# A change to a kernel

A Trainium2 kernel in raw Bass. Each change is traced through the code before it is run; then its result is given, and at the end why.

## The inputs

From the reference program:

~~~python
kernel_name = 'mk_sandwich_d1_jaxref_r4_0d2776'
~~~

The reference program's inputs, by name, type and shape:

~~~text
L0_attn_hidden_states: float32 [1, 2048, 1024]
L0_attn_Wq: float32 [1024, 1024]
L0_attn_Wk: float32 [1024, 1024]
L0_attn_Wv: float32 [1024, 1024]
L0_attn_Wo: float32 [1024, 1024]
L0_ffn_gate_codes: int32 [2752, 1024]
L0_ffn_gate_scales: float32 [2752, 16]
L0_ffn_up_codes: int32 [2752, 1024]
L0_ffn_up_scales: float32 [2752, 16]
L0_ffn_down_codes: int32 [1024, 2752]
L0_ffn_down_scales: float32 [1024, 43]
~~~

## The kernel

This version passes the check below. Parts that the changes do not touch are left out, as marked.

~~~python
from contextlib import ExitStack
import numpy as np
import concourse.bass as bass
from concourse import mybir
from concourse.alu_op_type import AluOpType as ALU
F32 = mybir.dt.float32
F16 = mybir.dt.float16
BF16 = mybir.dt.bfloat16
I32 = mybir.dt.int32
U32 = mybir.dt.uint32
ACT = mybir.ActivationFunctionType
AX_X = mybir.AxisListType.X
P = 128
S = 2048
E = 1024
HEADS = 16
D = E // HEADS
HALF = D // 2
I = 2752
BLOCK = 64
ST = S // P
KT = E // P
CH = 512
SC = S // CH
DV = D + 1
VW = 2 * DV
GW = 2 * P
NG = -(-I // GW)
HALF_TILE = I % P
IP = NG * GW
UNITS = KT * GW // CH
EPS = 1e-5
H_SCALE = 2.0 ** 10
W_SCALE = 2.0 ** 14
QKV_DOWN = 2.0 ** -20
GUARD = 57344.0
P_SHIFT = float(np.log(16.0))
MASKED = -(2.0 ** 100)
# ... lines 39 to 42 left out
ZERO_CODE = 7
# ... lines 44 to 55 left out
BELOW = [nf4_line(0, 0), nf4_line(1, 2), nf4_line(3, 4), nf4_line(5, 6)]
ABOVE = [nf4_line(8, 9), nf4_line(10, 11), nf4_line(12, 13), nf4_line(14, 15)]
class Signal:
    def __init__(self, sem, credit=0):
        self.sem, self.credit = sem, credit
    def done(self, item):
        return item + 1 + self.credit
    def room(self, item):
        return item + 1
class Loads:
    def __init__(self, sems, n=1):
        self.sems, self.n = sems, n
    def done(self, use):
        return (use + 1) * (16 * self.n)
class Step:
    def __init__(self, u, turn=None):
        self.u, self.turn = u, turn
    def has(self, k, n):
        return self.turn is not None or 0 <= self.u + k < n
    def item(self, k):
        return self.u + k if self.turn is None else self.turn * 2 + (self.u + k)
    def use(self, k):
        return (self.u + k) // 2 if self.turn is None else self.turn + (self.u + k) // 2
    def slot(self, k):
        return (self.u + k) % 2
# ... lines 81 to 91 left out
    def __init__(self, sem, base=0):
        self.sem, self.at = sem, base
    def one(self):
        self.at = self.at + 1
        return 1
def build(nc, x, wq, wk, wv, wo, cos, sin, codes, scales, scales_flat, out):
    ctx = ExitStack()
    with ctx:
        def sb(name, shape, dt, c=ctx):
            return c.enter_context(nc.sbuf_tensor(name, shape, dt))
        def ps(name, shape, dt, c):
            return c.enter_context(nc.psum_tensor(name, shape, dt))
        def sem(name):
            return ctx.enter_context(nc.semaphore(name))
        def signal(name, credit=0):
            return Signal(sem(name), credit)
        def loads(name, slots=1, n=1):
            return Loads([sem(f"{name}{i}") for i in range(slots)], n)
        qk_dram = nc.dram_tensor("qk_pairs", (2, HEADS, 2, D, S), F16, kind="Internal").ap()
        m_dram = nc.dram_tensor("row_max", (2, ST, P), F16, kind="Internal").ap()
        gu_dram = nc.dram_tensor("first_gate_up", (2, 2, UNITS, P, CH), F16, kind="Internal").ap()
        x1_dram = nc.dram_tensor("x1_rows", (S, E), F32, kind="Internal").ap()
# ... lines 114 to 116 left out
        o_rows = region1[:, :].bitcast(F32).rearrange("p (t e) -> p t e", t=ST)
        y_rows = region1[:, :].bitcast(F32).rearrange("p (t e) -> p t e", t=ST)
        wv_f32 = region2[:, 0:2 * KT * E].bitcast(F32).rearrange("p (k n) -> p k n", k=KT)
        v_rows = region2[:, :].rearrange("p (t h c) -> p t h c", t=ST, h=HEADS)
# ... lines 121 to 134 left out
        Q_, K_, O_, V_, G_, U_, D_ = range(7)
        def col(t, n):
            return t[:, n:n + 1]
# ... lines 138 to 147 left out
        def product(v, chain, n, cols, factor):
            v.tensor_scalar(col(coef, n), col(p2, cols[0]), factor, None, ALU.mult).then_inc(chain.sem, chain.one())
            for c in cols[1:]:
                v.wait_ge(chain.sem, chain.at)
                v.tensor_scalar(col(coef, n), col(coef, n), col(p2, c), None, ALU.mult).then_inc(chain.sem, chain.one())
        CHUNK = 2 * P
        GROUP = 4 * CHUNK
        NQ = S // CHUNK
# ... lines 156 to 160 left out
        NGH = len(groups3)
        PAIR = 2 * NGH
        items = [(qt, c) for qt in reversed(range(ST)) for c in range(-(-(qt + 1) // SC))]
        NI = len(items)
        NX = NI + 1
# ... lines 166 to 169 left out
        XLEAD, LAG_PV, P_RING, PT_RING = NGH + 8, 3, 2, 4
# ... lines 171 to 175 left out
        RING = 3
        FIRST_SLOTS = [4] + [3] * 12
        SECOND_SLOTS = [3, 2, 2] * 5 + [3, 2]
# ... lines 179 to 209 left out
        def both(which, head):
            return qk_dram[which, bass.ds(head, 1)].rearrange("a b r s -> (a b r) s")
        def part_of(which, head, n):
            return qk_dram[which, bass.ds(head, 1), n].rearrange("a r s -> (a r) s")
        def load_ring(sp, head):
            r = head % RING
            sp.dma_start(xq[r][:, :], both(0, head)).then_inc(d_X.sems[r], 16)
            for copy in range(2):
                sp.dma_start(xk[r][copy * D:(copy + 1) * D, :], part_of(1, head, 0)).then_inc(d_X.sems[r], 16)
        def load_low(sp, head):
            u = head % 2
            sp.dma_start(q2[u][0:D, :], part_of(0, head, 0)).then_inc(d_M.sems[u], 16)
            sp.dma_start(k2[u][0:D, :], part_of(1, head, 1)).then_inc(d_M.sems[u], 16)
# ... lines 223 to 239 left out
        def maximum(v, banks, head, k):
            qt, c = items[k]
            w = min(CH, (qt + 1) * P - c * CH)
            v.wait_ge(s_X.sem, s_X.done(head * NI + k))
            v.tensor_reduce(mx[:, qt, c:c + 1], banks[:, (head % 2 * NX + k) % 2, 0:w], AX_X, ALU.max,
                            negate=True).then_inc(s_xr.sem, 1)
        def turn_max(pe, banks, head):
            pe.wait_ge(s_nm.sem, s_nm.done(head))
            pe.transpose(banks[0:ST, (head % 2 * NX + NI) % 2, 0:P], nm[:, head % 2, :], ident[:, :]
                         ).then_inc(s_T.sem, 1)
        def shifted(v, banks, head):
            u = head % 2
            v.wait_ge(s_T.sem, s_T.done(head))
            v.wait_ge(d_ms.sems[u], d_ms.done(head // 2))
            v.tensor_scalar(m16[:, u, :], banks[0:ST, (u * NX + NI) % 2, 0:P], 1.0 / (D * GUARD),
                            shift[0:ST, 1:2], ALU.mult, ALU.add).then_inc(s_m.sem, 1)
        def row_maxima(v, head):
            v.wait_ge(s_xr.sem, s_xr.done(head * NI + NI - 1))
            v.tensor_reduce(nm[:, head % 2, :], mx[:, :, :], AX_X, ALU.min).then_inc(s_nm.sem, 1)
# ... lines 259 to 282 left out
            def _(sp):
                wv_v = wv.rearrange("(k p) n -> p k n", p=P)
                for m in range(3):
                    sp.dma_start(flat[:, m, :], scales_flat[m]).then_inc(d_flat.sems[0], 16)
                for k in range(KT):
                    sp.dma_start(wv_f32[:, k, :], wv_v[:, k, :]).then_inc(d_wv.sems[k], 16)
# ... lines 289 to 332 left out
            def _(a):
                a.wait_ge(s_fac0.sem, s_fac0.done(0))
                for k in range(KT):
                    a.activation(wv_pair[:, 0, k, :], wv_f32[:, k, :], ACT.Copy,
                                 scale=col(wfac, V_)).then_inc(s_wvhi.sem, 1)
        c0.close()
        def layernorm_stats(v, chain, parts, st, variance):
            for n, part in enumerate(parts):
                v.bn_stats(st[:, 6 * n:6 * n + 6], part).then_inc(chain.sem, chain.one())
            v.wait_ge(chain.sem, chain.at)
            v.sem_inc(chain.sem, chain.one())
            v.bn_aggr(st[:, 12:14], st[:, 0:12]).then_inc(variance.sem, 1)
        def inverse_root(pool, st, own, root, i):
            pool.tensor_tensor(st[:, 13:14], st[:, 13:14], eps[:, :], ALU.add).then_inc(own.sem, 1)
            pool.wait_ge(own.sem, own.done(i))
            pool.tensor_tensor(st[:, 14:15], st[:, 13:14], minus_half[:, :], ALU.pow).then_inc(root.sem, 1)
# ... lines 349 to 357 left out
        LEAD = 2 * UNITS
        PER = 3 * UNITS
        LINE_ROOM = [-2, -2, -1, 0, 1, 1, 2, 3]
        d_keep = loads("d_keep", 2)
        d_gu = loads("d_gu", 1, 4)
        def dequant_buffers(rows):
            cst, sst = rows[:, 0:2, :].bitcast(I32), rows[:, 2:4, :]
            line, below, above, code7 = rows[:, 4:8, :], rows[:, 8:10, :], rows[:, 10, :], rows[:, 11, :]
            return cst, sst, line, below, above, code7
# ... lines 367 to 384 left out
        def one_line(a, buffers, n, k):
            _, _, line, _, _, code7 = buffers
            slope = (BELOW + ABOVE)[k][0]
            a.wait_ge(s_use.sem, n * 6 + (6 + LINE_ROOM[k]))
            a.activation(line[:, k % 4, :], code7, ACT.Identity, scale=slope,
                         bias=offsets[:, k:k + 1]).then_inc(s_L.sem, 1)
        def lines_below(a, buffers, n, slot, use):
            cst, code7 = buffers[0], buffers[5]
            a.wait_ge(d_st.sems[slot], d_st.done(use))
            a.wait_ge(s_L.sem, s_L.done(n * 8 + (-1)))
            a.activation(code7, cst[:, slot, :], ACT.Identity, bias=offsets[:, 8:9]).then_inc(s_c7.sem, 1)
            a.wait_ge(s_c7.sem, s_c7.done(n))
            for k in range(4):
                one_line(a, buffers, n, k)
        def lines_above(a, buffers, n):
            for k in range(4, 8):
                one_line(a, buffers, n, k)
# ... lines 402 to 404 left out
            def first(out, k, op):
                v.wait_ge(s_L.sem, s_L.done(n * 8 + (k + 1)))
                v.scalar_tensor_tensor(out=out, in0=line[:, k % 4, :], scalar=0.0,
                                       in1=line[:, (k + 1) % 4, :], op0=op, op1=op).then_inc(s_use.sem, 1)
            def more(out, k, op):
                v.wait_ge(s_L.sem, s_L.done(n * 8 + k))
                v.wait_ge(s_use.sem, n * 6 + (6 + {2: 1, 3: 2, 6: 4, 7: 5}[k]))
                v.tensor_tensor(out, out, line[:, k % 4, :], op).then_inc(s_use.sem, 1)
# ... lines 413 to 426 left out
        def weight_low(v, buffers, n, slot, m, lo_out, hi_out):
            v.wait_ge(s_whi.sem, s_whi.done(n))
            v.scalar_tensor_tensor(out=lo_out, in0=buffers[3][:, slot, :], scalar=col(wfac, G_ + m),
                                   in1=hi_out, op0=ALU.mult, op1=ALU.subtract).then_inc(s_wlo.sem, 1)
        FREE_TILE = 9
# ... lines 432 to 463 left out
                def rows(i):
                    sp.wait_ge(s_h.sem, s_h.room(i))
                    sp.dma_start(xt[:, i % 2, :], x_tiles[i]).then_inc(d_x.sems[i % 2], 16)
                def weights(i):
                    sp.wait_ge(s_wm.sem, s_wm.room(i))
                    for m in range(3):
                        sp.dma_start(wst[:, i % 2, m, :], w_parts[m][i]).then_inc(d_ws.sems[i % 2], 16)
                def store_unit(n):
                    m, q = divmod(n, UNITS)
                    sp.wait_ge(s_wlo.sem, s_wlo.done(n))
                    sp.dma_start(gu_dram[m, :, q].rearrange("a p c -> p a c"), keep[:, n % 2, :, :]
                                 ).then_inc(d_keep.sems[n % 2], 16)
# ... lines 476 to 498 left out
                def transposes(i, u):
                    pe.wait_ge(s_h.sem, s_h.done(i))
                    pe.wait_ge(s_tlo.sem, s_tlo.room(i))
                    for k in range(KT):
                        mm = pe.transpose(tp[:, u, k, :], ht[:, u, k * P:(k + 1) * P], ident[:, :])
                    mm.then_inc(s_T1.sem, 1)
# ... lines 505 to 524 left out
                def hi(i, u):
                    a.wait_ge(s_T1.sem, s_T1.done(i))
                    a.activation(hT[:, 0, :, bass.ds(i * P, P)], tp[:, u, :, :], ACT.Copy).then_inc(s_thi.sem, 1)
                def v_hi(i, u):
                    a.wait_ge(s_V.sem, s_V.done(i))
                    a.activation(v_rows[:, bass.ds(i, 1), :, 0:D].rearrange("p a h d -> p (a h) d"),
                                 vp[:, u, :, :].rearrange("p n (h d) -> p (n h) d", d=D), ACT.Copy,
                                 scale=QKV_DOWN).then_inc(s_vhi.sem, 1)
# ... lines 533 to 567 left out
                def weights(i):
                    v.wait_ge(d_ws.sems[i % 2], d_ws.done(i // 2))
                    for m in range(3):
                        mx = v.tensor_reduce(wmax[:, m, i:i + 1], wst[:, i % 2, m, :], AX_X, ALU.max,
                                             apply_absolute_value=True)
                    mx.then_inc(s_wm.sem, 1)
                def statistics(i):
                    u = i % 2
                    chain = Count(s_c1, i * CHAIN1)
                    v.wait_ge(d_x.sems[u], d_x.done(i // 2))
                    layernorm_stats(v, chain, (xt[:, u, 0:CH], xt[:, u, CH:E]), st1[:, u, :], s_var1)
# ... lines 579 to 587 left out
                def part(n, steps):
                    if n < LEAD:
                        for k in steps:
                            dequantise(v, ahead, n, n % 2, k)
                def first_low(n):
                    weight_low(v, ahead, n, n % 2, n // UNITS, keep[:, n % 2, 1, :], keep[:, n % 2, 0, :])
                def lo(i, u):
                    v.wait_ge(s_thi.sem, s_thi.done(i))
                    v.tensor_tensor(hT[:, 1, :, bass.ds(i * P, P)], tp[:, u, :, :],
                                    hT[:, 0, :, bass.ds(i * P, P)], ALU.subtract).then_inc(s_tlo.sem, 1)
# ... lines 598 to 604 left out
                def factors():
                    chain = Count(s_c1, ST * CHAIN1)
                    v.wait_ge(s_wm.sem, s_wm.done(ST - 1))
                    v.tensor_reduce(absmax[:, 0:3], wmax[:, :, :], AX_X, ALU.max).then_inc(s_fac1.sem, 1)
                    v.wait_ge(s_all1.sem, s_all1.done(0))
                    powers(v, chain, Q_, O_ + 1)
                    product(v, chain, 0, [Q_, K_], 2.0 ** -11)
                    product(v, chain, 1, [V_, O_], 2.0 ** -18)
                    v.wait_ge(chain.sem, chain.at)
                    v.sem_inc(s_pow.sem, 1)
                    v.wait_ge(s_wthi.sem, s_wthi.done(0))
                    v.scalar_tensor_tensor(out=wt_pair[:, 0, 1, :, :], in0=wt[:, 0, :, :], scalar=col(wfac, Q_),
                                           in1=wt_pair[:, 0, 0, :, :], op0=ALU.mult,
                                           op1=ALU.subtract).then_inc(s_wtlo.sem, 1)
# ... lines 619 to 682 left out
        FIRST_J = 4
# ... lines 684 to 689 left out
                def load(t, u):
                    sp.wait_ge(s_wtlo.sem, s_wtlo.room(t * 2 + u))
                    w = (wq, wk)[u]
                    sp.dma_start(wt[:, u, :, :], w[bass.ds(t, 1)].rearrange("a p (k c) -> p (a k) c", c=P)
                                 ).then_inc(d_wt.sems[u], 16)
# ... lines 695 to 710 left out
            def _(pool):
                pool.memset(k2[0][D:P, :], GUARD).then_inc(s_guard.sem, 1)
# ... lines 713 to 739 left out
                def weights(t, u):
                    a.wait_ge(d_wt.sems[u], d_wt.done(t))
                    a.wait_ge(s_pq.sem, s_pq.room((t * 2 + u) * SC + SC - 1))
                    a.activation(wt_pair[:, u, 0, :, :], wt[:, u, :, :], ACT.Copy,
                                 scale=col(wfac, (Q_, K_)[u])).then_inc(s_wthi.sem, 1)
# ... lines 745 to 784 left out
                def weights(t, u):
                    v.wait_ge(s_wthi.sem, s_wthi.done(t * 2 + u))
                    v.scalar_tensor_tensor(out=wt_pair[:, u, 1, :, :], in0=wt[:, u, :, :],
                                           scalar=col(wfac, (Q_, K_)[u]), in1=wt_pair[:, u, 0, :, :],
                                           op0=ALU.mult, op1=ALU.subtract).then_inc(s_wtlo.sem, 1)
# ... lines 790 to 823 left out
        def n0(u, g):
            return u * NGH + g
# ... lines 826 to 836 left out
        shared = sb("shared", [P, 8, S], F16)
# ... lines 838 to 870 left out
        def low_index(t, u, g):
            return (t * 2 + u) * n_lo[by_pool[g]] + rank[g]
# ... lines 873 to 899 left out
                def slot(y, at):
                    z = at(XLEAD)
                    if z and by_pool[z[2]]:
                        low_halves(pool, *z)
# ... lines 904 to 990 left out
                def slot(y, at):
                    z = at(XLEAD)
                    if z:
                        exponentials(*z)
# ... lines 995 to 1058 left out
        def scaled_variance(v, st, n, variance):
            v.tensor_scalar(st[:, 13:14], st[:, 13:14], col(coef, n), col(coef, n), ALU.mult, ALU.mult
                            ).then_inc(variance.sem, 1)
        def norm_scale(v, chain, st, n):
            v.tensor_scalar(st[:, 14:15], st[:, 14:15], col(coef, n), None, ALU.mult).then_inc(chain.sem, chain.one())
            v.wait_ge(chain.sem, chain.at)
            return v.tensor_scalar(st[:, 15:16], st[:, 12:13], st[:, 14:15], -1.0, ALU.mult, ALU.mult)
        with nc.Block() as block:
# ... lines 1067 to 1078 left out
                def step(st):
                    if st.has(-1, ST):
                        i, u = st.item(-1), st.slot(-1)
                        sp.wait_ge(s_x1.sem, s_x1.done(i))
                        sp.dma_start(x1_dram[bass.ds(i * P, P), :], xres[:, u, :]).then_inc(d_x1.sems[u], 16)
                    if st.has(1, ST):
                        load(st)
                for n in range(-2, ST + 2):
                    step(Step(n))
                    if n == 2:
                        sp.wait_ge(s_wolo.sem, s_wolo.done(KT - 1))
                        for m in range(2):
                            for part in range(2):
                                sp.dma_start(wgu_first[:, m, part, :].rearrange("p (q c) -> p q c", c=CH),
                                             gu_dram[m, part].rearrange("q p c -> p q c")).then_inc(d_gu.sems[0], 16)
                for u in range(2):
                    sp.wait_ge(d_x1.sems[u], d_x1.done(ST // 2))
            @block.gpsimd
            def _(pool):
                with pool.Fori(0, ST // 2) as it:
                    for u in range(2):
                        pool.wait_ge(s_var4.sem, s_var4.done(it * 2 + u))
                        inverse_root(pool, st4[:, u, 0:16], s_eps4, s_root4, it * 2 + u)
                        pool.wait_ge(s_var5.sem, s_var5.done(it * 2 + u))
                        inverse_root(pool, st4[:, u, 16:36], s_eps5, s_root5, it * 2 + u)
            @block.tensor
            def _(pe):
                for s in (s_t4, s_mm, s_t5):
                    pe.sem_inc(s.sem, s.credit)
                def product(u, n, k):
                    for a, b in ((0, 0), (0, 1), (1, 0)):
                        mm = pe.matmul(ap4[:, u, n, :], oT[:, u, a, k, :], wo_pair[:, b, k, n * CH:(n + 1) * CH],
                                       start=(k == 0 and a == b), stop=(k == KT - 1 and a == 1))
                    return mm
                def step(st):
                    if st.has(1, ST):
                        i = st.item(1)
                        pe.wait_ge(s_ol4.sem, s_ol4.room(i))
                        for k in range(KT):
                            mm = pe.transpose(tp4[:, k, :], o_rows[:, i, k * P:(k + 1) * P], ident[:, :])
                        mm.then_inc(s_t4.sem, 1)
                    if st.has(0, ST):
                        i, u = st.item(0), st.slot(0)
                        pe.wait_ge(s_ol4.sem, s_ol4.done(i))
                        pe.wait_ge(s_x1.sem, s_x1.room(i))
                        if i == 0:
                            for k in range(KT):
                                pe.wait_ge(s_wolo.sem, s_wolo.done(k))
                                for n in range(2):
                                    mm = product(u, n, k)
                        else:
                            for n in range(2):
                                for k in range(KT):
                                    mm = product(u, n, k)
                        mm.then_inc(s_mm.sem, 1)
                    if st.has(-2, ST):
                        i, u = st.item(-2), st.slot(-2)
                        pe.wait_ge(s_xn.sem, s_xn.done(i))
                        pe.wait_ge(s_xlo.sem, s_xlo.room(i))
                        for k in range(KT):
                            mm = pe.transpose(tp5[:, k, :], xn[:, u, k * P:(k + 1) * P], ident[:, :])
                        mm.then_inc(s_t5.sem, 1)
                for n in range(-2, ST + 2):
                    step(Step(n))
            @block.scalar
            def _(a):
                def weights(tiles):
                    for k in tiles:
                        a.activation(wo_pair[:, 0, k, :], wo_raw[k], ACT.Copy, scale=col(wfac, O_)
                                     ).then_inc(s_wohi.sem, 1)
                for n in range(2):
                    a.wait_ge(d_wo.sems[n], d_wo.done(0))
                def step(st):
                    if st.has(-3, ST):
                        i = st.item(-3)
                        a.wait_ge(s_t5.sem, s_t5.done(i))
                        a.activation(xnT[:, 0, :, bass.ds(i * P, P)], tp5[:, :, :], ACT.Copy
                                     ).then_inc(s_xhi.sem, 1)
                    if st.has(1, ST):
                        i, u = st.item(1), st.slot(1)
                        a.wait_ge(s_t4.sem, s_t4.done(i))
                        a.wait_ge(s_mm.sem, s_mm.room(i))
                        a.activation(oT[:, u, 0, :, :], tp4[:, :, :], ACT.Copy).then_inc(s_ohi.sem, 1)
                    if st.has(-1, ST):
                        i, u = st.item(-1), st.slot(-1)
                        a.wait_ge(s_rs.sem, s_rs.done(i))
                        a.activation(ap4[:, u, :, :], ap4[:, u, :, :], ACT.Identity,
                                     bias=st4[:, u, 15:16], scale=st4[:, u, 14:15]).then_inc(s_ap.sem, 1)
                weights(range(2))
                for n in range(-2, ST + 3):
                    step(Step(n))
                    if n == -1:
                        weights(range(2, KT))
            @block.vector
            def _(v):
                for s in (s_ol4, s_x1, s_xn, s_xlo):
                    v.sem_inc(s.sem, s.credit)
                def weights(tiles):
                    for k in tiles:
                        v.wait_ge(s_wohi.sem, s_wohi.done(k))
                        v.scalar_tensor_tensor(out=wo_pair[:, 1, k, :], in0=wo_raw[k], scalar=col(wfac, O_),
                                               in1=wo_pair[:, 0, k, :], op0=ALU.mult,
                                               op1=ALU.subtract).then_inc(s_wolo.sem, 1)
                def step(st):
                    if st.has(-3, ST):
                        i = st.item(-3)
                        v.wait_ge(s_xhi.sem, s_xhi.done(i))
                        v.tensor_tensor(xnT[:, 1, :, bass.ds(i * P, P)], tp5[:, :, :],
                                        xnT[:, 0, :, bass.ds(i * P, P)], ALU.subtract).then_inc(s_xlo.sem, 1)
                    if st.has(1, ST):
                        i, u = st.item(1), st.slot(1)
                        v.wait_ge(s_ohi.sem, s_ohi.done(i))
                        v.tensor_tensor(oT[:, u, 1, :, :], tp4[:, :, :], oT[:, u, 0, :, :],
                                        ALU.subtract).then_inc(s_ol4.sem, 1)
                    if st.has(-1, ST):
                        i, u = st.item(-1), st.slot(-1)
                        chain = Count(s_c4, i * CHAIN4)
                        s1, s2 = st4[:, u, 0:16], st4[:, u, 16:36]
                        v.wait_ge(s_mm.sem, s_mm.done(i))
                        layernorm_stats(v, chain, (ap4[:, u, 0, :], ap4[:, u, 1, :]), s1, s_raw4)
                        v.wait_ge(s_raw4.sem, s_raw4.done(i))
                        scaled_variance(v, s1, 1, s_var4)
                        v.wait_ge(s_root4.sem, s_root4.done(i))
                        norm_scale(v, chain, s1, 1).then_inc(s_rs.sem, 1)
                        v.wait_ge(d_xr.sems[u], d_xr.done(st.use(-1)))
                        v.wait_ge(s_ap.sem, s_ap.done(i))
                        v.tensor_tensor(xres[:, u, :], ap4[:, u, :, :].rearrange("p n c -> p (n c)"), xres[:, u, :],
                                        ALU.add).then_inc(s_x1.sem, 1)
                        v.wait_ge(s_x1.sem, s_x1.done(i))
                        layernorm_stats(v, chain, (xres[:, u, 0:CH], xres[:, u, CH:E]), s2, s_var5)
                        v.wait_ge(s_root5.sem, s_root5.done(i))
                        v.tensor_scalar(s2[:, 14:15], s2[:, 14:15], H_SCALE, None, ALU.mult).then_inc(chain.sem, chain.one())
                        v.wait_ge(chain.sem, chain.at)
                        v.wait_ge(s_t5.sem, s_t5.room(i))
                        v.tensor_scalar(xn[:, u, :], xres[:, u, :], s2[:, 12:13], s2[:, 14:15], ALU.subtract,
                                        ALU.mult).then_inc(s_xn.sem, 1)
                weights(range(2))
                for n in range(-2, ST + 3):
                    step(Step(n))
                    if n == -1:
                        weights(range(2, KT))
        c4.close()
        c5 = ctx.enter_context(ExitStack())
        wgu = [ring, head0[:, :, :].rearrange("p (m a) c -> p m a c", m=2)]
        st6 = maxima[:, 0:32].rearrange("p (u c) -> p u c", u=2)
        work = dequant_buffers(shared[:, 0:6, :].bitcast(F32).rearrange("p r (h n) -> p (r h) n", n=CH))
        inter = shared[:, 6:8, :].rearrange("p u (a t c) -> p u a t c", a=2, t=2)
        wd = wo_ahead
        sg = sb("sg", [P, 2, CH], F32, c5)
        gp = ps("gp", [P, 2, 2, CH], F32, c5)
        yp = ps("yp", [P, 4, CH], F32, c5)
        s_g = signal("s_g")
        s_u = signal("s_u", 1)
        s_sg = signal("s_sg")
        s_it = signal("s_it", 2)
        s_ihi = signal("s_ihi")
        s_ilo = signal("s_ilo", 2)
        s_y = signal("s_y", 16)
        s_add = signal("s_add", 4)
        s_z = signal("s_z")
        late = wgu[NG % 2][:, :, :, :].rearrange("p m a c -> p (m a c)").bitcast(F32).rearrange(
            "p (b e) -> p b e", e=E)
        X1_RING = 4
        x1t, yn = late, work[2].rearrange("p (u n) c -> p u (n c)", u=2)
        d_x1l = loads("d_x1l", X1_RING)
        d_out = loads("d_out", X1_RING)
        s_mean6 = signal("s_mean6")
        s_half6 = signal("s_half6")
        SHARED_FROM = ST - 4
        s_var6 = signal("s_var6")
        s_eps6 = signal("s_eps6")
        s_root6 = signal("s_root6")
        s_rs6 = signal("s_rs6")
        s_yn = signal("s_yn", 2)
        s_out = signal("s_out", 2)
        out_tiles = out.rearrange("(t p) e -> t p e", p=P)
        x1_tiles = x1_dram.rearrange("(t p) e -> t p e", p=P)
        EVS = 2 * SC
        ADDS = 8 * SC
        def group_events(last):
            ev = []
            r = e = 0
            for c in range(SC):
                for _ in range(2):
                    ev += [("DQ", r), ("EV", e)]
                    r, e = r + 1, e + 1
                if c:
                    ev.append(("ADD", c - 1, r))
                    r += 1
            ev.append(("ADD", SC - 1, r))
            if last:
                ev = [(kind, e) for e in range(SC) for kind in ("DQ", "EV")]
                ev += [("EV", 4), ("ADD", 0, 0, SC), ("EV", 5), ("ADD", 1, 0, SC), ("EV", 6), ("ADD", 2, 0, 2),
                       ("EV", 7), ("ADD", 2, 2, SC), ("ADD", 3, 0, SC)]
            return ev
        assert SC == UNITS == 4
        def unit_place(r, par):
            m, q = divmod(r, UNITS)
            cols = slice(q * CH, (q + 1) * CH)
            if m == 0:
                return 2, wd[:, 0, cols], wd[:, 1, cols], q
            return m - 1, wgu[1 - par][:, m - 1, 0, cols], wgu[1 - par][:, m - 1, 1, cols], q
        def short_places(r, par):
            m, q = divmod(r, UNITS)
            hi_all, lo_all = ([wgu[1 - par][:, to, part, q * CH:(q + 1) * CH].rearrange("p (k c) -> p k c", c=GW)
                               for to in range(2)] for part in range(2))
            unit = work[3][:, r % 2, :].rearrange("p (k c) -> p k c", c=GW)
            full, short, up_to = slice(0, P), slice(P, P + HALF_TILE), slice(P + HALF_TILE, GW)
            if m == 1:
                gate = slice(0, P + HALF_TILE)
                return [(unit[:, :, gate], hi_all[0][:, :, gate], lo_all[0][:, :, gate])]
            return [(unit[:, :, full], hi_all[1][:, :, full], lo_all[1][:, :, full]),
                    (unit[:, :, short], hi_all[0][:, :, up_to], lo_all[0][:, :, up_to])]
        def groups(body):
            for g in range(NG):
                body(g, g % 2, g == NG - 1, g == NG - 2)
        assert NG % 2 == 1 and LEAD % 2 == 0 and PER % 2 == 0 and HALF_TILE * 2 == P == I - (NG * GW - P) + HALF_TILE
        with nc.Block() as block:
            @block.sync
            def _(sp):
                def body(g, par, last, short_next):
                    for r in range(UNITS if last else PER):
                        m, _, _, q = unit_place(r, par)
                        load_unit(sp, work, g * PER + (LEAD + r), r % 2, m, g if r < UNITS else g + 1, q,
                                  doubled=last and m == 2 and q >= UNITS // 2)
                groups(body)
                sp.wait_ge(s_u.sem, s_u.done((NG - 1) * EVS - 1))
                def load_row(i):
                    u = i % X1_RING
                    if i >= X1_RING:
                        sp.wait_ge(d_out.sems[u], d_out.done(i // X1_RING - 1))
                    sp.dma_start(x1t[:, u, :], x1_tiles[i]).then_inc(d_x1l.sems[u], 16)
                for i in range(X1_RING - 1):
                    load_row(i)
                for i in range(ST):
                    if i + X1_RING - 1 < ST:
                        load_row(i + X1_RING - 1)
                    sp.wait_ge(s_out.sem, s_out.done(i))
                    if i >= SHARED_FROM:
                        sp.wait_ge(s_half6.sem, s_half6.done(i - SHARED_FROM))
                    sp.dma_start(out_tiles[i], x1t[:, i % X1_RING, :]).then_inc(d_out.sems[i % X1_RING], 16)
                for u in range(X1_RING):
                    sp.wait_ge(d_out.sems[u], d_out.done(ST // X1_RING - 1))
            @block.gpsimd
            def _(pool):
                pool.memset(y_rows[:, :, :], 0.0).then_inc(s_z.sem, 1)
                pool.sem_inc(s_out.sem, s_out.credit)
                def output(i):
                    u = i % X1_RING
                    pool.wait_ge(d_x1l.sems[u], d_x1l.done(i // X1_RING))
                    pool.wait_ge(s_yn.sem, s_yn.done(i))
                    cols = slice(0, CH if i >= SHARED_FROM else E)
                    pool.tensor_tensor(x1t[:, u, cols], x1t[:, u, cols], yn[:, i % 2, cols], ALU.add
                                       ).then_inc(s_out.sem, 1)
                for i in range(ST):
                    pool.wait_ge(s_var6.sem, s_var6.done(i))
                    inverse_root(pool, st6[:, i % 2, :], s_eps6, s_root6, i)
                    if i:
                        output(i - 1)
                output(ST - 1)
            @block.tensor
            def _(pe):
                pe.sem_inc(s_u.sem, s_u.credit)
                pe.sem_inc(s_y.sem, s_y.credit)
                pe.wait_ge(d_gu.sems[0], d_gu.done(0))
                def body(g, par, last, short_next):
                    def gate_up(c, tiles):
                        tok = slice(c * CH, (c + 1) * CH)
                        for t in tiles:
                            e = c * 2 + t
                            pe.wait_ge(s_it.sem, s_it.room(g * EVS + e))
                            if last and t == 1:
                                for k in range(KT):
                                    col0 = k * GW + P
                                    for a, b in ((0, 0), (0, 1), (1, 0)):
                                        mm = pe.matmul(gp[:, 1, 0, :], wgu[par][:, 0, a, col0:col0 + P],
                                                       xnT[:, b, k, tok], start=(k == 0 and a == b),
                                                       stop=(k == KT - 1 and a == 1))
                                mm.then_inc(s_u.sem, 1)
                                continue
                            for m, s in ((0, s_g), (1, s_u)):
                                for k in range(KT):
                                    if e == 0 and k % 2 == 0:
                                        pe.wait_ge(s_wlo.sem, s_wlo.done(g * PER + (m * UNITS + k // 2)))
                                    col0 = k * GW + t * P
                                    for a, b in ((0, 0), (0, 1), (1, 0)):
                                        mm = pe.matmul(gp[:, e % 2, m, :], wgu[par][:, m, a, col0:col0 + P],
                                                       xnT[:, b, k, tok], start=(k == 0 and a == b),
                                                       stop=(k == KT - 1 and a == 1))
                                mm.then_inc(s.sem, 1)
                    def down(c, rows):
                        pe.wait_ge(s_ilo.sem, s_ilo.done(g * EVS + (c * 2 + 1)))
                        for j in rows:
                            for n in range(2):
                                d = c * 8 + j * 2 + n
                                pe.wait_ge(s_add.sem, s_add.room(g * ADDS + d))
                                for t in range(2):
                                    if d < 2:
                                        pe.wait_ge(s_wlo.sem, s_wlo.done(g * PER + (LEAD + t * 2 + n)))
                                    if last and t == 1:
                                        for b in range(2):
                                            mm = pe.matmul(yp[:, d % 4, :], inter[:, c % 2, 0, 1, j * P:(j + 1) * P],
                                                           wd[:, b, E + n * CH:E + (n + 1) * CH],
                                                           start=False, stop=(b == 1))
                                        continue
                                    for a, b in ((0, 0), (0, 1), (1, 0)):
                                        mm = pe.matmul(yp[:, d % 4, :], inter[:, c % 2, a, t, j * P:(j + 1) * P],
                                                       wd[:, b, t * E + n * CH:t * E + (n + 1) * CH],
                                                       start=(t == 0 and a == b), stop=(t == 1 and a == 1))
                                mm.then_inc(s_y.sem, 1)
                    both, all_rows = range(2), range(SC)
                    gate_up(0, both)
                    gate_up(1, both)
                    if last:
                        gate_up(2, [0])
                        down(0, all_rows)
                        gate_up(2, [1])
                        down(1, all_rows)
                        gate_up(3, [0])
                        down(2, range(2))
                        gate_up(3, [1])
                        down(2, range(2, SC))
                    else:
                        down(0, all_rows)
                        gate_up(2, both)
                        down(1, all_rows)
                        gate_up(3, both)
                        down(2, all_rows)
                    down(3, all_rows)
                groups(body)
            @block.scalar
            def _(a):
                def body(g, par, last, short_next):
                    def weight_high(r):
                        m, hi_out, _, _ = unit_place(r, par)
                        a.wait_ge(s_w.sem, s_w.done(g * PER + (LEAD + r)))
                        if r < UNITS:
                            a.wait_ge(s_y.sem, s_y.done(g * ADDS + (-1)))
                        else:
                            a.wait_ge(s_u.sem, s_u.done(g * EVS + (-1)))
                        if short_next and r >= UNITS:
                            for unit, hi, _ in short_places(r, par):
                                op = a.activation(hi, unit, ACT.Copy, scale=col(wfac, G_ + m))
                            op.then_inc(s_whi.sem, 1)
                            return
                        a.activation(hi_out, work[3][:, r % 2, :], ACT.Copy, scale=col(wfac, G_ + m)
                                     ).then_inc(s_whi.sem, 1)
                    def inter_high(e):
                        a.wait_ge(s_it.sem, s_it.done(g * EVS + e))
                        a.wait_ge(s_y.sem, s_y.room(g * ADDS + (e // 2 * 8 + 7)))
                        if last and e % 2 == 1:
                            a.activation(inter[0:HALF_TILE, e // 2 % 2, 0, 1, :], sg[HALF_TILE:P, 1, :], ACT.Copy)
                            a.activation(inter[HALF_TILE:P, e // 2 % 2, 1, 1, :], sg[HALF_TILE:P, 1, :], ACT.Copy
                                         ).then_inc(s_ihi.sem, 1)
                            return
                        a.activation(inter[:, e // 2 % 2, 0, e % 2, :], sg[:, e % 2, :], ACT.Copy
                                     ).then_inc(s_ihi.sem, 1)
                    def high(of):
                        if of and of[0] == "DQ":
                            weight_high(of[1])
                        elif of:
                            inter_high(of[1])
                    before = None
                    for kind, at, *unit in group_events(last):
                        r = (None if last else unit[0]) if kind == "ADD" else at
                        if kind == "EV" and last and at % 2 == 1:
                            a.wait_ge(s_u.sem, s_u.done(g * EVS + at))
                            a.wait_ge(s_ilo.sem, s_ilo.room(g * EVS + at))
                            a.activation(sg[HALF_TILE:P, 1, :], gp[0:HALF_TILE, 1, 0, :], ACT.Silu,
                                         scale=coef[0:HALF_TILE, 2:3]).then_inc(s_sg.sem, 1)
                            high(before)
                            before = ("EV", at)
                        elif kind == "EV":
                            a.wait_ge(s_g.sem, s_g.done(g * EVS + (at // 2 if last else at)))
                            a.wait_ge(s_ilo.sem, s_ilo.room(g * EVS + at))
                            a.activation(sg[:, at % 2, :], gp[:, at % 2, 0, :], ACT.Silu, scale=col(coef, 2)
                                         ).then_inc(s_sg.sem, 1)
                            high(before)
                            before = ("EV", at)
                        elif r is not None:
                            lines_below(a, work, g * PER + (LEAD + r), r % 2, g * (PER // 2) + ((LEAD + r) // 2))
                            high(before)
                            lines_above(a, work, g * PER + (LEAD + r))
                            before = ("DQ", r)
                        else:
                            if at:
                                high(before)
                            for i in range(at * SC + unit[0], at * SC + unit[1]):
                                squares(i)
                                if i > at * SC + unit[0]:
                                    norm_rows(i - 1)
                            norm_rows(at * SC + unit[1] - 1)
                            if not at:
                                high(before)
                            before = None
                    high(before)
                def squares(i):
                    u = i % 2
                    a.wait_ge(s_mean6.sem, s_mean6.done(i))
                    a.wait_ge(s_out.sem, s_out.room(i))
                    if i - 2 >= SHARED_FROM:
                        a.wait_ge(s_half6.sem, s_half6.done(i - 2 - SHARED_FROM))
                    a.activation(yn[:, u, :], y_rows[:, i, :], ACT.Square, bias=st6[:, u, 2:3],
                                 scale=col(coef, 5), accum_out=st6[:, u, 13:14]).then_inc(s_var6.sem, 1)
                def norm_rows(i):
                    u = i % 2
                    a.wait_ge(s_rs6.sem, s_rs6.done(i))
                    a.activation(yn[:, u, :], y_rows[:, i, :], ACT.Identity, bias=st6[:, u, 15:16],
                                 scale=st6[:, u, 12:13]).then_inc(s_yn.sem, 1)
                a.sem_inc(s_yn.sem, s_yn.credit)
                groups(body)
            @block.vector
            def _(v):
                for s in (s_it, s_ilo, s_add):
                    v.sem_inc(s.sem, s.credit)
                def body(g, par, last, short_next):
                    def add(c, k):
                        d = c * 8 + k
                        j, n = divmod(k, 2)
                        y_at = y_rows[:, c * SC + j, n * CH:(n + 1) * CH]
                        v.wait_ge(s_y.sem, s_y.done(g * ADDS + d))
                        v.wait_ge(s_add.sem, s_add.room(g * ADDS + d))
                        if last:
                            i = c * SC + j
                            if n == 0:
                                v.wait_ge(s_yn.sem, s_yn.room(i))
                            v.scalar_tensor_tensor(out=y_at, in0=yp[:, d % 4, :], scalar=1.0, in1=y_at, op0=ALU.mult,
                                                   op1=ALU.add, accum_out=st6[:, i % 2, n:n + 1]
                                                   ).then_inc(s_add.sem, 1)
                            return
                        v.tensor_tensor(y_at, yp[:, d % 4, :], y_at, ALU.add).then_inc(s_add.sem, 1)
                    def low(of):
                        if of and of[0] == "DQ":
                            r = of[1]
                            m, hi_out, lo_out, _ = unit_place(r, par)
                            if short_next and r >= UNITS:
                                v.wait_ge(s_whi.sem, s_whi.done(g * PER + (LEAD + r)))
                                for unit, hi, lo in short_places(r, par):
                                    op = v.scalar_tensor_tensor(out=lo, in0=unit, scalar=col(wfac, G_ + m), in1=hi,
                                                                op0=ALU.mult, op1=ALU.subtract)
                                op.then_inc(s_wlo.sem, 1)
                                return
                            weight_low(v, work, g * PER + (LEAD + r), r % 2, m, lo_out, hi_out)
                        elif of:
                            e = of[1]
                            v.wait_ge(s_ihi.sem, s_ihi.done(g * EVS + e))
                            if last and e % 2 == 1:
                                rows = slice(HALF_TILE, P)
                                v.tensor_tensor(inter[rows, e // 2 % 2, 0, 1, :], sg[rows, 1, :],
                                                inter[rows, e // 2 % 2, 1, 1, :], ALU.subtract).then_inc(s_ilo.sem, 1)
                                return
                            v.tensor_tensor(inter[:, e // 2 % 2, 1, e % 2, :], sg[:, e % 2, :],
                                            inter[:, e // 2 % 2, 0, e % 2, :], ALU.subtract
                                            ).then_inc(s_ilo.sem, 1)
                    before = None
                    for kind, at, *unit in group_events(last):
                        r = (None if last else unit[0]) if kind == "ADD" else at
                        if kind == "EV":
                            v.wait_ge(s_sg.sem, s_sg.done(g * EVS + at))
                            v.wait_ge(s_u.sem, s_u.done(g * EVS + at))
                            if last and at % 2 == 1:
                                rows = slice(HALF_TILE, P)
                                v.scalar_tensor_tensor(out=sg[rows, 1, :], in0=gp[rows, 1, 0, :],
                                                       scalar=coef[rows, 3:4], in1=sg[rows, 1, :], op0=ALU.mult,
                                                       op1=ALU.mult).then_inc(s_it.sem, 1)
                            else:
                                v.scalar_tensor_tensor(out=sg[:, at % 2, :], in0=gp[:, at % 2, 1, :],
                                                       scalar=col(coef, 3), in1=sg[:, at % 2, :], op0=ALU.mult,
                                                       op1=ALU.mult).then_inc(s_it.sem, 1)
                            low(before)
                            before = ("EV", at)
                        elif r is not None:
                            for step in range(8):
                                dequantise(v, work, g * PER + (LEAD + r), r % 2, step)
                                if step == 0:
                                    low(before)
                                if kind == "ADD":
                                    add(at, step)
                            before = ("DQ", r)
                        else:
                            if at:
                                low(before)
                            for j in range(*unit):
                                i = at * SC + j
                                add(at, j * 2)
                                add(at, j * 2 + 1)
                                minus_mean(i)
                                if j > unit[0]:
                                    factors(i - 1)
                                if j > unit[0] + 1 and i - 2 >= SHARED_FROM:
                                    second_half(i - 2)
                            factors(i)
                            if at == SC - 1:
                                for j in range(ST - 2, ST):
                                    second_half(j)
                            if not at:
                                low(before)
                            before = None
                    low(before)
                def minus_mean(i):
                    st = st6[:, i % 2, :]
                    v.wait_ge(s_add.sem, s_add.done((NG - 1) * ADDS + (i * 2 + 1)))
                    v.tensor_scalar(st[:, 2:3], st[:, 0:1], st[:, 1:2], col(coef, 6), ALU.add, ALU.mult
                                    ).then_inc(s_mean6.sem, 1)
                def factors(i):
                    st = st6[:, i % 2, :]
                    v.wait_ge(s_root6.sem, s_root6.done(i))
                    v.tensor_scalar(st[:, 12:13], st[:, 14:15], col(coef, 4), None, ALU.mult)
                    v.tensor_scalar(st[:, 15:16], st[:, 2:3], st[:, 14:15], 32.0, ALU.mult, ALU.mult
                                    ).then_inc(s_rs6.sem, 1)
                def second_half(i):
                    u = i % X1_RING
                    v.wait_ge(d_x1l.sems[u], d_x1l.done(i // X1_RING))
                    v.wait_ge(s_yn.sem, s_yn.done(i))
                    v.tensor_tensor(x1t[:, u, CH:E], x1t[:, u, CH:E], yn[:, i % 2, CH:E], ALU.add
                                    ).then_inc(s_half6.sem, 1)
                v.wait_ge(s_z.sem, s_z.done(0))
                groups(body)
        c5.close()
def kernel(**inputs):
    import concourse.bacc as bacc
    from concourse.bass_utils import run_bass_kernel_spmd
    x = np.ascontiguousarray(inputs["L0_attn_hidden_states"]).reshape(S, E)
    order = [h * D + 2 * i + odd for t in range(KT) for odd in range(2) for h in (2 * t, 2 * t + 1)
             for i in range(HALF)]
    def tiled(w):
        w = np.ascontiguousarray(w)[:, order].reshape(KT, P, KT, P)
        return np.ascontiguousarray(w.transpose(2, 1, 0, 3)).reshape(KT, P, E)
    inv_freq = (1.0 / np.float32(10000.0) ** (np.arange(0, D, 2, dtype=np.float32) / np.float32(D))
                ).astype(np.float32)
    angle = np.arange(S, dtype=np.float32)[:, None] * inv_freq[None, :]
    cos = np.ascontiguousarray(np.tile(np.cos(angle.astype(np.float64)).astype(np.float32).T, (4, 1)))
    sin = np.ascontiguousarray(np.tile(np.sin(angle.astype(np.float64)).astype(np.float32).T, (4, 1)))
    def padded(a, axis, n):
        widths = [(0, 0), (0, 0)]
        widths[axis] = (0, n - a.shape[axis])
        return np.pad(np.ascontiguousarray(a), widths)
    arrays = {"x": x, "wq": tiled(inputs["L0_attn_Wq"]), "wk": tiled(inputs["L0_attn_Wk"]),
              "wv": np.ascontiguousarray(inputs["L0_attn_Wv"]), "wo": np.ascontiguousarray(inputs["L0_attn_Wo"]),
              "cos": cos, "sin": sin}
    for name in ("gate", "up"):
        c = padded(inputs[f"L0_ffn_{name}_codes"], 0, IP).T.reshape(KT, P, NG, GW)
        arrays[f"{name}_codes"] = np.ascontiguousarray(c.transpose(2, 1, 0, 3)).reshape(NG, P, KT * GW)
        s = padded(inputs[f"L0_ffn_{name}_scales"], 0, IP).T.reshape(KT, 2, NG, GW)
        arrays[f"{name}_scales"] = np.ascontiguousarray(s.transpose(2, 1, 0, 3)).reshape(NG, 2, KT * GW)
    c = padded(inputs["L0_ffn_down_codes"], 1, IP).T.reshape(NG, 2, P, E)
    arrays["down_codes"] = np.ascontiguousarray(c.transpose(0, 2, 1, 3)).reshape(NG, P, 2 * E)
    s = padded(inputs["L0_ffn_down_scales"], 1, IP // BLOCK).T.reshape(NG, 2, 2, E)
    arrays["down_scales"] = np.ascontiguousarray(s.transpose(0, 2, 1, 3)).reshape(NG, 2, 2 * E)
    for name in ("gate", "up", "down"):
        flat = np.ascontiguousarray(inputs[f"L0_ffn_{name}_scales"])
        arrays[f"{name}_flat"] = flat.reshape(P, I * E // BLOCK // P)
    nc = bacc.Bacc("TRN2", target_bir_lowering=False, num_devices=1)
    t = {k: nc.dram_tensor(f"in_{k}", a.shape, mybir.dt.from_np(a.dtype), kind="ExternalInput").ap()
         for k, a in arrays.items()}
    out = nc.dram_tensor("out_0", (S, E), F32, kind="ExternalOutput").ap()
    names = ("gate", "up", "down")
    build(nc, t["x"], t["wq"], t["wk"], t["wv"], t["wo"], t["cos"], t["sin"],
          [t[f"{n}_codes"] for n in names], [t[f"{n}_scales"] for n in names],
          [t[f"{n}_flat"] for n in names], out)
    r = run_bass_kernel_spmd(nc, [{f"in_{k}": a for k, a in arrays.items()}], core_ids=[0])
    return r.results[0]["out_0"].reshape(1, S, E)
~~~

## The check

Each version is built for the chip and then run in the instruction-level simulator with its race detector on. The run must end, and the outputs must be finite and agree with the reference within bounds. A version can fail by a data race, a semaphore race, a deadlock, NaN or inf, wrong values, a read of memory that it has not written, or a refusal by the build. The simulator fills memory that was never written with NaN and refuses most reads of bytes that still belong to an earlier tile.

## Change 1, to the kernel above

~~~diff
--- before.py
+++ after.py
@@ -1251,6 +1251,7 @@
         s_rs6 = signal("s_rs6")
         s_yn = signal("s_yn", 2)
         s_out = signal("s_out", 2)
+        squared = [work[n].rearrange("p n c -> p (n c)") for n in (1, 3)]
         out_tiles = out.rearrange("(t p) e -> t p e", p=P)
         x1_tiles = x1_dram.rearrange("(t p) e -> t p e", p=P)
         EVS = 2 * SC
@@ -1475,14 +1476,14 @@
                 def squares(i):
                     u = i % 2
                     a.wait_ge(s_mean6.sem, s_mean6.done(i))
-                    a.wait_ge(s_out.sem, s_out.room(i))
-                    if i - 2 >= SHARED_FROM:
-                        a.wait_ge(s_half6.sem, s_half6.done(i - 2 - SHARED_FROM))
-                    a.activation(yn[:, u, :], y_rows[:, i, :], ACT.Square, bias=st6[:, u, 2:3],
+                    a.activation(squared[u], y_rows[:, i, :], ACT.Square, bias=st6[:, u, 2:3],
                                  scale=col(coef, 5), accum_out=st6[:, u, 13:14]).then_inc(s_var6.sem, 1)
                 def norm_rows(i):
                     u = i % 2
                     a.wait_ge(s_rs6.sem, s_rs6.done(i))
+                    a.wait_ge(s_out.sem, s_out.room(i))
+                    if i - 2 >= SHARED_FROM:
+                        a.wait_ge(s_half6.sem, s_half6.done(i - 2 - SHARED_FROM))
                     a.activation(yn[:, u, :], y_rows[:, i, :], ACT.Identity, bias=st6[:, u, 15:16],
                                  scale=st6[:, u, 12:13]).then_inc(s_yn.sem, 1)
                 a.sem_inc(s_yn.sem, s_yn.credit)
@@ -1500,8 +1501,6 @@
                         v.wait_ge(s_add.sem, s_add.room(g * ADDS + d))
                         if last:
                             i = c * SC + j
-                            if n == 0:
-                                v.wait_ge(s_yn.sem, s_yn.room(i))
                             v.scalar_tensor_tensor(out=y_at, in0=yp[:, d % 4, :], scalar=1.0, in1=y_at, op0=ALU.mult,
                                                    op1=ALU.add, accum_out=st6[:, i % 2, n:n + 1]
                                                    ).then_inc(s_add.sem, 1)
@@ -1583,6 +1582,7 @@
                 def factors(i):
                     st = st6[:, i % 2, :]
                     v.wait_ge(s_root6.sem, s_root6.done(i))
+                    v.wait_ge(s_yn.sem, s_yn.room(i))
                     v.tensor_scalar(st[:, 12:13], st[:, 14:15], col(coef, 4), None, ALU.mult)
                     v.tensor_scalar(st[:, 15:16], st[:, 2:3], st[:, 14:15], 32.0, ALU.mult, ALU.mult
                                     ).then_inc(s_rs6.sem, 1)
~~~

### Trace

1. The diff, hunk by hunk.
 - Hunk 1 names `squared`: flattened views of `work[1]` and `work[3]`.
 - Hunk 2 sends the output of `squares` from `yn[:, u]` to `squared[u]`, and moves the `s_out.room(i)` and `s_half6` waits from `squares` to `norm_rows`.
 - Hunk 3 drops `s_yn.room(i)` from `add`, ahead of the accumulator writes into `st6[:, i%2, 0:2]`.
 - Hunk 4 puts that wait in `factors(i)`, before the writes of `st6` columns 12 and 15.

2. Shapes and bytes. `dequant_buffers` returns (cst, sst, line, below, above, code7), so index 1 is `sst` (F32 rows 2:4) and index 3 is `below` (rows 8:10). Each is [P, 2, 512] with adjacent rows, flattening to [P, 1024], the shape of `y_rows[:, i, :]`. Row 2 starts at `shared` row 1 and row 8 at `shared` row 4. `yn` is rows 4:8; `inter` is `shared[:, 6:8]`. Nothing overlaps and nothing is allocated. The operand is F32 SBUF written by ScalarE, which is legal.

3. Are `sst` and `below` still live at `squares(0)`? The last group's events are DQ0 EV0 DQ1 EV1 DQ2 EV2 DQ3 EV3 EV4, then ADD 0. Loads run over `range(UNITS)`, r = 0..3, so no DMA comes later. `weight_high(3)` reads `below[1]` at EV3 on ScalarE; `weight_low(3)` reads it at EV3 on VectorE. `dequantise` is left out, but its calls for r = 3 precede `weight_low(3)` on the vector queue.

 `squares(0)` waits for `s_mean6`; `minus_mean(0)` waits for `s_add`; `add` waits for `s_y`. `down(0)` waits `s_wlo.done(g * PER + (LEAD + t * 2 + n))`, reaching unit 3. So `weight_low(3)` has finished, and through `s_whi` so has `weight_high(3)`. The reuse is ordered.

4. Rewriting `squared[u]`: `squares(2)` against `squares(0)`. The first raises `s_var6`, GpSimd raises `s_root6`, and `factors(0)` waits for it. Vector order is minus_mean(0), minus_mean(1), factors(0), add(2), minus_mean(2). `squares(2)` waits for the last of these. The same holds for every i, as `factors(i)` also closes each ADD segment. No one reads the squares.

5. What did the removed `add` wait protect? With credit 2, `s_yn.room(i)` = i+1 means `norm_rows(i-2)` is done. Take i = 2, slot 0.
 - Columns 0 and 1: `minus_mean(0)` read them. Its `s_mean6` leads through squares, GpSimd and `s_root6` to `factors(0)`, before `add(2)`.
 - Column 2: `squares(0)` reads it as bias, finished by `s_root6`. Does `factors(0)`, which also reads it, finish before `minus_mean(2)` writes it? `minus_mean(2)` waits for both adds of row 2, issued after `factors(0)`; the Trainium skill's PSUM page calls the VectorE queue strict FIFO, and the DVE page says the next op waits for the pipe to empty. A wait on the later add therefore covers the earlier read.
 - Column 13: `squares(2)` writes it after GpSimd finished with row 0, by `s_root6`.
 - Column 14: GpSimd writes it for row 2 after `s_var6`, which follows `minus_mean(2)`, hence after both reads in `factors(0)`.
 - Columns 12 and 15: `norm_rows(0)` reads them; `factors(2)` now waits s_yn ≥ 3, which is two credits plus row 0.

6. `yn` reuse. `norm_rows(2)` waits `s_out.room(2)` = 3: two credits plus `output(0)`. For i = 14 it also waits for `second_half(12)`, and for i = 15 for `second_half(13)`. These come before the only remaining write of `yn[u]`, so both readers are done. The first write, in `norm_rows(0)`, is later than before, after the last use of the lines.

7. Could the moved waits form a cycle? ScalarE order at the tail: sq12, sq13, nr12, sq14, nr13, sq15, nr14, nr15. VectorE: mm12, mm13, f12, mm14, f13, sh12, mm15, f14, sh13, f15, sh14, sh15. f14 needs nr12 and sq14, neither needing f14. nr14 needs f14, sh12 and output(12); output(12) follows root(13) and needs nr12. f15 needs sq15 and nr13. nr15 needs sh13, f15 and output(13), which follows root(14). All resolve. At the start, f0 and f1 need s_yn ≥ 1 and 2, met by the credit.

 Middle trip: nr7 needs output(5), which needs root(6), thus sq6, ahead of nr7. f7 needs nr5, ahead of the sq7 it already needs. The row loads are untouched by this; from row 4 on, `load_row` itself waits only for an older store.

8. Increments are unchanged in number and engine; the waits moved are thresholds already used. Values: `accum_out` still collects the squares in column 13, whatever the output buffer.

9. No fault was found. The riskiest access is the write of `squared[1]` over `below`, closed by the `s_wlo` wait in `down`; next is column 2 of `st6`, closed by the `s_add` wait in `minus_mean`. The forecast is a pass.

Verdict before the run: it passes the check (chance of passing: 90 in 100).

### Result

The version passed the check. It also gave the right result on a Trainium2 chip.

## Why change 1 passed

A near version failed with a data race:

~~~text
RaceCondition: Single-core race (core 0)
WRITE(shared) without proper synchronization with prior op WRITE(shared) which is Activation instruction #2440, but this WRITE is only synchronized with Activation instructions through #2439.
Prior Instruction I-33216 : ACT Activation wait:S[s_mean6]>=1 out=[dt.float32@shared_set+4096:[[8192, 128], [1, 1024]], dt.float32@maxima_set+13:[[256, 128], [1, 1]]] in=[dt.float32@region1_set:[[16384, 128], [1, 1024]], dt.float32@maxima_set+2:[[256, 128], [1, 1]], dt.float32@coef_set+5:[[8, 128], [1, 1]], 0] func=ActivationFunctionType.Square  update:S[s_var6]++1
[cut]
~~~

From that version to this one:

~~~diff
--- before.py
+++ after.py
@@ -1252,5 +1252,5 @@
         s_yn = signal("s_yn", 2)
         s_out = signal("s_out", 2)
-        squared = work[3].rearrange("p n c -> p (n c)")
+        squared = [work[n].rearrange("p n c -> p (n c)") for n in (1, 3)]
         out_tiles = out.rearrange("(t p) e -> t p e", p=P)
         x1_tiles = x1_dram.rearrange("(t p) e -> t p e", p=P)
@@ -1477,5 +1477,5 @@
                     u = i % 2
                     a.wait_ge(s_mean6.sem, s_mean6.done(i))
-                    a.activation(squared, y_rows[:, i, :], ACT.Square, bias=st6[:, u, 2:3],
+                    a.activation(squared[u], y_rows[:, i, :], ACT.Square, bias=st6[:, u, 2:3],
                                  scale=col(coef, 5), accum_out=st6[:, u, 13:14]).then_inc(s_var6.sem, 1)
                 def norm_rows(i):
~~~

The place that could most easily break is the reuse of the scratch for the squares. `squares(i)` waits only for `s_mean6.done(i)`, which `minus_mean(i)` raises, and `minus_mean(1)` stands ahead of `factors(0)` on the vector queue. So nothing tells `squares(1)` that `squares(0)` has completed.

`squared[u]`, over `work[1]` and `work[3]`, keeps neighbours apart. A slot returns two rows later. By then `squares(0)` has raised `s_var6`, `inverse_root` has raised `s_root6`, and `factors(0)` has waited for it before `add` and `minus_mean(2)`, which `squares(2)` waits for.

The near version had one `squared` on `work[3]`. The message names the prior write: a Square with `wait:S[s_mean6]>=1` on `shared_set+4096`, which is F32 row 8 of `shared`, the start of `work[3]`. That is `squares(0)`, instruction #2440. The other write is not named; it is likely `squares(1)`, synchronised only through #2439. The rule comes from the message, for Activation instructions: a second write to the same bytes needs a wait or an explicit drain that covers the first, even from the same engine. The Trainium skill's PSUM page calls the ScalarE queue strict FIFO, so harm on a chip is unclear; the near version on a chip is not run.

The trace in hindsight. The forecast was right. No step's conclusion is false. Step 5 quotes the DVE page's drain without its limit, as that page adds that a next op which is not held starts earlier; what remains for the column 2 read is the queue order and the pass. Step 4 decided it: `s_var6`, `s_root6`, `factors(0)`, `minus_mean(2)` order `squares(2)` after `squares(0)`. It tested only the two-row distance; the one-row pair, where the near version failed, was left to the two slots without being stated. The closing step ranked `squared[1]` over `below` as riskiest, and that access held.

Recounted and sound: `s_yn.room(2)` is 3, two credits plus row 0; `s_out.room(7)` is 8, two credits plus `output(0)` to `output(5)`; the tail orders in step 7.

Step 3 rested in part on `dequantise`, left out, as it said. The pass settles, for the simulator, the reuse of `sst` and `below`, the `st6` columns and the moved waits.

To carry over. When an activation kept only for its `accum_out` gets a new scratch output, check that consecutive writes to the same bytes are joined by a semaphore chain that covers the earlier write; otherwise count the slots until such a chain exists.
